# A change to a kernel

A Trainium2 kernel in raw Bass. Each change is traced through the code before it is run; then its result is given, and at the end why.

## The inputs

From the reference program:

~~~python
kernel_name = 'mk_gnn_resnorm_d1_gnn_r8_7d9113'
_drawn_inputs = setup_inputs
def setup_inputs(seed: int=0):
    np.random.seed(seed)
    _w = jnp.asarray
    def _rec_inputs():
        import jax
        import jax.numpy as jnp
        _gk = jax.random.key(seed)
        x = -0.000202 + 1 * jax.random.normal(jax.random.fold_in(_gk, 1), (6250, 128), jnp.float32)
        src = jax.random.randint(jax.random.fold_in(_gk, 2), (100000,), 0, 6250, jnp.int32)
        dst = jax.random.randint(jax.random.fold_in(_gk, 3), (100000,), 0, 6250, jnp.int32)
        _o = jnp.argsort(dst, stable=True)
        src = src[_o]
        dst = dst[_o]
        edge_attr_10 = 0.000254407 + 0.99978 * jax.random.normal(jax.random.fold_in(_gk, 11), (100000, 10), jnp.float32)
        return (x, src, dst, edge_attr_10)
    x, src, dst, edge_attr_10 = _rec_inputs()
    def _L0_gnn_setup():
        import jax, jax.numpy as jnp
        import numpy as np
        N_NODES = 6250
        N_EDGES = 100000
        NODE_DIM = 128
        EDGE_DIM = 10
        IN_DIM = 2 * NODE_DIM + EDGE_DIM
        BN_EPS = 1e-05
        key = jax.random.key(seed)
        ks = jax.random.split(key, 8)
        h = jax.random.normal(ks[0], (N_NODES, NODE_DIM), dtype=jnp.float32)
        edge_index = jax.random.randint(ks[1], (2, N_EDGES), 0, N_NODES, dtype=jnp.int64)
        edge_feat = jax.random.normal(ks[2], (N_EDGES, EDGE_DIM), dtype=jnp.float32)
        scale = 1.0 / np.sqrt(IN_DIM)
        gate_w = jax.random.normal(ks[3], (IN_DIM, NODE_DIM), dtype=jnp.float32) * scale
        gate_b = jax.random.normal(ks[4], (NODE_DIM,), dtype=jnp.float32) * scale
        cand_w = jax.random.normal(ks[5], (IN_DIM, NODE_DIM), dtype=jnp.float32) * scale
        cand_b = jax.random.normal(ks[6], (NODE_DIM,), dtype=jnp.float32) * scale
        bn_gamma = jnp.ones((NODE_DIM,), dtype=jnp.float32)
        bn_beta = jnp.zeros((NODE_DIM,), dtype=jnp.float32)
        return {'h': h, 'edge_index': edge_index, 'edge_feat': edge_feat, 'gate_w': gate_w, 'gate_b': gate_b, 'cand_w': cand_w, 'cand_b': cand_b, 'bn_gamma': bn_gamma, 'bn_beta': bn_beta}
    _L0_gnn_all = _L0_gnn_setup()
    _L0_gnn_in = {k: v for k, v in _L0_gnn_all.items() if k in ('gate_w', 'gate_b', 'cand_w', 'cand_b', 'bn_gamma', 'bn_beta')}
    del _L0_gnn_all
    return {'x': x, 'src': src, 'dst': dst, 'edge_attr_10': edge_attr_10, 'L0_gnn_gate_w': _L0_gnn_in['gate_w'], 'L0_gnn_gate_b': _L0_gnn_in['gate_b'], 'L0_gnn_cand_w': _L0_gnn_in['cand_w'], 'L0_gnn_cand_b': _L0_gnn_in['cand_b'], 'L0_gnn_bn_gamma': _L0_gnn_in['bn_gamma'], 'L0_gnn_bn_beta': _L0_gnn_in['bn_beta']}
def setup_inputs(seed=0):
    import zlib
    import numpy as np
    out = dict(_drawn_inputs(seed))
    spreads = {'L0_gnn_bn_gamma': (1.0, 0.2), 'L0_gnn_bn_beta': (0.0, 0.1)}
    factors = {'L0_gnn_gate_b': 8.0, 'L0_gnn_cand_b': 8.0}
    for name, (base, spread) in spreads.items():
        noise = np.random.default_rng([zlib.crc32(name.encode()), seed]).standard_normal(out[name].shape)
        drawn = base * np.exp(spread * noise) if base else spread * noise
        out[name] = jnp.asarray(drawn.astype(out[name].dtype))
    for name, factor in factors.items():
        out[name] = (out[name] * factor).astype(out[name].dtype)
    return out
~~~

## The kernel

This version passes the check below. Parts that the changes do not touch are left out, as marked.

~~~python
from contextlib import ExitStack
import concourse.bass as bass
from concourse import mybir
P = 128
ALU = mybir.AluOpType
ACT = mybir.ActivationFunctionType
F32 = mybir.dt.float32
BF16 = mybir.dt.bfloat16
I32 = mybir.dt.int32
U32 = mybir.dt.uint32
AX_X = mybir.AxisListType.X
BN_EPS = 1e-5
LN_EPS = 1e-5
def gnn_kernel(nc, x, src, dst, edge_attr, gate_w, gate_b, cand_w, cand_b, gamma, beta, out):
    N, D = x.shape
    E, A = edge_attr.shape
    D2 = 2 * D
    NB = -(-N // P)
    LAST = N - (NB - 1) * P
    assert D == P and NB % 2 == 1 and NB % 7 == 0
    CH = 17
    EP = -(-E // (P * 2 * CH)) * 2 * CH
    TAIL = E - (P - 1) * EP
    assert 0 < TAIL <= EP
    STAGES = EP // CH
    STAGES1 = 8
    COLS = [(0, STAGES1 * CH), (STAGES1 * CH, EP)]
    EARLY = NB - (STAGES - STAGES1)
    assert STAGES % 2 == 0 and STAGES1 % 2 == 0 and EARLY >= 4
    K = 6 * A
    LO = K
    KR = K + 4
    DST = KR // 2 - 1
    REC = KR // 2
    assert 2 * KR == P and N < 1 << 14
    G = 4
    RING = 4
    OHR = 8
    tiles = (E + NB * (P - 1)) // P
    GROUPS = -(-tiles // (G * OHR)) * OHR
    T = GROUPS * G
    ITERS = GROUPS // OHR
    GROWS = G * P
    SPARE = T * P
    assert EP - TAIL <= P
    GH = G.bit_length() - 1
    FILL = 8
    FROWS = T // FILL
    NCH = 7
    CB = NB // NCH
    CW = CB * D
    PE_BLOCKS = 16
    PE_SQUARES = 24
    LN_LAG = 5
    ACT_OUT = 5
    with ExitStack() as ctx:
        def sb(name, shape, dt=F32):
            return ctx.enter_context(nc.sbuf_tensor(name, shape, dt))
        def psum(name, shape, dt=F32):
            return ctx.enter_context(nc.psum_tensor(name, shape, dt))
        def sem(name):
            return ctx.enter_context(nc.semaphore(name))
        records = nc.dram_tensor("records", [SPARE + GROWS * P // G, REC], F32, kind="Internal").ap()
        dst_table = nc.dram_tensor("dst_table", [NB * P, D2], F32, kind="Internal").ap()
        ident = sb("ident", [P, P])
# ... lines 66 to 69 left out
        tile_iota = sb("tile_iota", [NB, T])
        w_src = sb("w_src", [P, D2])
        w_dst = sb("w_dst", [P, D2])
        w_edge = sb("w_edge", [A, D2])
        bias_row = sb("bias_row", [1, D2])
        w_parts = sb("w_parts", [A, 3, D2], BF16)
        w_stack = sb("w_stack", [P, 2, D2], BF16)
        ident_bf = sb("ident_bf", [P, P], BF16)
        minus_ident = sb("minus_ident", [P, P], BF16)
        gamma_row = sb("gamma_row", [1, D2])
        gb = sb("gb", [P, D2])
        ranking = sb("ranking", [P, 7 * EP])
        def rank_buf(k, dt=F32):
            return ranking[:, k * EP:(k + 1) * EP] if dt is F32 else ranking[:, k * EP:(k + 1) * EP].bitcast(dt)
        src_i, dst_i, lo_i, row_i = (rank_buf(k, I32) for k in range(4))
        lo_f, pos, spare = (rank_buf(k) for k in (4, 5, 6))
        hi_f = sb("hi_f", [P, EP], BF16)
        count = sb("count", [P, NB])
        first = sb("first", [P, NB])
        total_f = sb("total_f", [NB, 1])
        total_i = sb("total_i", [NB, 1], I32)
        block_tiles = sb("block_tiles", [NB, 1])
        block_end = sb("block_end", [NB, 1])
        tiles_below = sb("tiles_below", [NB, NB])
        begun = sb("begun", [NB, T])
        tile_block = sb("tile_block", [1, GROUPS, G])
        BITS = (NB - 1).bit_length()
        assert BITS * G <= 24
        packed = sb("packed", [1, GROUPS])
        group_blocks = sb("group_blocks", [1, GROUPS], I32)
        stage = sb("stage", [P, 2, CH, REC])
        stage_bf = stage[:, :, :, :].bitcast(BF16)
        stage_row = sb("stage_row", [P, 2, CH], I32)
        x_in = sb("x_in", [P, RING, D])
        x_t = sb("x_t", [P, 2, D])
        src_parts = sb("src_parts", [P, NB * 3 * D2], BF16)
        dst_out = sb("dst_out", [P, RING, D2])
        shared = sb("shared", [P, EP * A])
        attr = shared[:, :].rearrange("p (t a) -> p t a", a=A)
        rec = sb("rec", [P, RING, G, REC])
        rec_bf = rec[:, :, :, :].bitcast(BF16)
        assert RING * G * D2 + G * P <= 7 * EP
        hot_t = ranking[:, 7 * EP - G * P:].bitcast(BF16).rearrange("p (b n) -> p b n", b=2)
        dst_rows = ranking[:, 0:RING * G * D2].rearrange("p (r j d) -> p r j d", r=RING, j=G)
        hot = sb("hot", [P, OHR, G * P])
        assert FROWS * REC + 2 * D2 <= OHR * G * P
        fill = hot[:, :, :].rearrange("p u n -> p (u n)")[:, 0:FROWS * REC].rearrange("p (r c) -> p r c", c=REC)
        src_rest = hot[:, :, :].rearrange("p u n -> p (u n)")[:, OHR * G * P - 2 * D2:].rearrange("p (b d) -> p b d", b=2)
        attr_t = sb("attr_t", [P, 2, G // 2 * P], BF16)
        GW = G * D2
        z = shared[:, 0:2 * GW].rearrange("p (s w) -> p s w", s=2)
        neg = shared[:, 2 * GW:4 * GW].rearrange("p (s w) -> p s w", s=2)
        parts = shared[:, 4 * GW:6 * GW].rearrange("p (s w) -> p s w", s=2)
        message = shared[:, 6 * GW:7 * GW].rearrange("p (s w) -> p s w", s=2)
# ... lines 124 to 129 left out
        BUF = (0, 1, 0, 1, 0, 1, 2)
# ... lines 131 to 144 left out
        z_ps = psum("z_ps", [P, 2, GW])
# ... lines 146 to 148 left out
        def src_ps(b):
            return z_ps[:, b, 0:D2]
        def dst_ps(b):
            return z_ps[:, b, 512:512 + D2]
        def src_part(nb, k):
            return src_parts[:, bass.ds(nb * (3 * D2) + k * D2, D2)]
        S = {}
        def mk(*names):
            for n in names:
                S[n] = sem(n)
            return [S[n] for n in names]
        (src_loaded, dst_loaded, attr_loaded, weights_loaded, consts_ready, gate_turned) = mk(
            "src_loaded", "dst_loaded", "attr_loaded", "weights_loaded", "consts_ready", "gate_turned")
        (cleared, src_split, counted, rows_ready, base_ps, base_step) = mk(
            "cleared", "src_split", "counted", "rows_ready", "base_ps", "base_step")
        (packing, filled, taken_up, tile_blocks_ready, gb_ps, gb_ready) = mk(
            "packing", "filled", "taken_up", "tile_blocks_ready", "gb_ps", "gb_ready")
        scattered = [sem(f"scattered{i}") for i in range(2)]
        x_loaded = [sem(f"x_loaded{i}") for i in range(RING)]
        dst_stored = [sem(f"dst_stored{i}") for i in range(RING)]
        late_x_loaded = [sem(f"late_x_loaded{i}") for i in range(2)]
        late_dst_stored = [sem(f"late_dst_stored{i}") for i in range(2)]
        (x_turned, x_t_ready, maps_done, src_read, dst_read, rest_ready, middle_ready, low_ready) = mk(
            "x_turned", "x_t_ready", "maps_done", "src_read", "dst_read", "rest_ready", "middle_ready", "low_ready")
        (eq_done, scan_done, placed, idents_ready, w_cleared, w_split, w_stacked, attr_ps_ready, parts_staged) = mk(
            "eq_done", "scan_done", "placed", "idents_ready", "w_cleared", "w_split", "w_stacked", "attr_ps_ready", "parts_staged")
        rec_loaded = [sem(f"rec_loaded{i}") for i in range(RING)]
        gathered = [sem(f"gathered{i}") for i in range(RING)]
        (hot_ready, turned, hot_t_ready, z_done, z_added, logs_ready, parts_ready, gate_ready,
         message_ready, summed, agg_added) = mk(
            "hot_ready", "turned", "hot_t_ready", "z_done", "z_added", "logs_ready", "parts_ready",
            "gate_ready", "message_ready", "summed", "agg_added")
        (xs_loaded, x_beta_ready, part_sum, col_sum, mean_ready, centered, squared, part_sq, sq_sum, var_ready,
         rstd_ready, t_ready, f_abs, f_exp, f_log, softplus_x, y_ready, stats_ready, mv_ready, f_rstd, f_shift, newton_done, node_newton_done, node_product, var_sum, scaled, f_out, act_out,
         out_stored, nstep) = mk(
            "xs_loaded", "x_beta_ready", "part_sum", "col_sum", "mean_ready", "centered", "squared", "part_sq", "sq_sum",
            "var_ready", "rstd_ready", "t_ready", "f_abs", "f_exp", "f_log", "softplus_x", "y_ready", "stats_ready",
            "mv_ready", "f_rstd", "f_shift", "newton_done", "node_newton_done", "node_product", "var_sum", "scaled", "f_out", "act_out", "out_stored", "nstep")
        def newton_step(eng, engine, r, v, q, done, count):
            engine.tensor_tensor(q, v, r, ALU.mult).then_inc(done, 1)
            eng.wait_ge(done, count + 1)
            engine.tensor_tensor(q, q, r, ALU.mult).then_inc(done, 1)
            eng.wait_ge(done, count + 2)
            engine.tensor_scalar(q, q, -0.5, 1.5, ALU.mult, ALU.add).then_inc(done, 1)
            eng.wait_ge(done, count + 3)
            engine.tensor_tensor(r, r, q, ALU.mult).then_inc(done, 1)
            eng.wait_ge(done, count + 4)
        def after(eng, semaphore, value):
            if not isinstance(value, int) or value > 0:
                eng.wait_ge(semaphore, value)
        U = OHR
        def steps(eng, lag, step, count=GROUPS, peeled=1):
            for it in range(peeled):
                for u in range(U):
                    step(it * U, u)
            if peeled < count // U:
                with eng.Fori(peeled, count // U) as it:
                    for u in range(U):
                        step(it * U, u)
            for u in range(count % U + lag):
                step(count - count % U, u)
        def live(base, u, lag, count=GROUPS):
            return not isinstance(base, int) or 0 <= base + u - lag < count
        def fills(base, u, lag, inc):
            return base * (inc // RING) + ((u - lag) // RING + 1) * inc
        def blocks_of(engine, g):
            word = nc.values_load(group_blocks[0:1, bass.ds(g, 1)], engines=(engine,), min_val=0, max_val=(1 << BITS * G) - 1,
                                  skip_runtime_bounds_check_because="each block was capped before they were packed")
            return [((word >> (BITS * j)) & ((1 << BITS) - 1)).with_bounds(min_val=0, max_val=NB - 1) for j in range(G)]
        block = ctx.enter_context(nc.Block())
        @block.sync
        def _(sp):
# ... lines 221 to 223 left out
            def load_block(base, u):
                nb, r = base + u, u % RING
                after(sp, x_turned, nb - RING + 1)
                sp.dma_start(x_in[:, r, :], x[bass.ds(nb * P, P), :]).then_inc(x_loaded[r], 16)
            def store_block(base, u):
                nb, r = base + u - 6, (u - 6) % RING
                sp.wait_ge(dst_read, nb + 1)
                sp.dma_start(dst_table[bass.ds(nb * P, P), :], dst_out[:, r, :]).then_inc(dst_stored[r], 16)
            def blocks_step(base, u):
                if live(base, u, 0, EARLY):
                    load_block(base, u)
                if live(base, u, 6, EARLY):
                    store_block(base, u)
                if base == 0 and u == 5:
                    sp.wait_ge(cleared, 4)
                    sp.dma_start(shared[0:P - 1, :], edge_attr[0:(P - 1) * EP, :].rearrange("(p t) a -> p (t a)", t=EP)).then_inc(attr_loaded, 16)
                    sp.dma_start(shared[P - 1:P, 0:TAIL * A], edge_attr[(P - 1) * EP:E, :].rearrange("(p t) a -> p (t a)", p=1)).then_inc(attr_loaded, 16)
                    sp.dma_start(dst_i[0:P - 1, :], dst[0:(P - 1) * EP].rearrange("(p t) -> p t", t=EP)).then_inc(dst_loaded, 16)
                    sp.dma_start(dst_i[P - 1:P, 0:TAIL], dst[(P - 1) * EP:E].rearrange("(p t) -> p t", p=1)).then_inc(dst_loaded, 16)
# ... lines 243 to 248 left out
            def late_load(i, h, rows=P):
                nb = i * 2 + (EARLY + h)
                sp.wait_ge(x_turned, nb - 1)
                sp.dma_start(x_in[0:rows, h, :], x[bass.ds(nb * P, rows), :]).then_inc(late_x_loaded[h], 16)
            def late_store(i, h):
                nb = i * 2 + (EARLY + h)
                sp.wait_ge(dst_read, nb + 1)
                sp.dma_start(dst_table[bass.ds(nb * P, P), :], dst_out[:, h, :]).then_inc(late_dst_stored[h], 16)
            LATE = (NB - EARLY) // 2
            sp.wait_ge(x_turned, EARLY)
# ... lines 259 to 272 left out
            def load_records(base, u):
                g, r = base + u, u % RING
                after(sp, z_added, g - RING + 1)
                sp.dma_start(rec[:, r, :, :].rearrange("p j c -> p (j c)"),
                             rec_in[bass.ds(g, 1)].rearrange("g p w -> (g p) w")).then_inc(rec_loaded[r], 16)
            steps(sp, 0, load_records)
            sp.wait_ge(z_done, GROUPS)
            sp.dma_start(xs[:, 0:(NB - 1) * D].rearrange("p (b d) -> p b d", d=D),
                         x[0:(NB - 1) * P, :].rearrange("(b p) d -> p b d", p=P)).then_inc(xs_loaded, 16)
# ... lines 282 to 291 left out
        def _(pool):
            pool.iota(node_iota[:, :], pattern=[[1, P]], base=0, channel_multiplier=0,
                      allow_small_or_imprecise_dtypes=True).then_inc(consts_ready, 1)
            pool.iota(tile_iota[:, :], pattern=[[1, T]], base=0, channel_multiplier=0,
                      allow_small_or_imprecise_dtypes=True).then_inc(consts_ready, 1)
            pool.iota(pos[:, :], pattern=[[1, EP]], base=SPARE - TAIL, channel_multiplier=0,
                      allow_small_or_imprecise_dtypes=True).then_inc(consts_ready, 1)
            pool.memset(ones[:, :], 1.0).then_inc(consts_ready, 1)
            pool.memset(stage_bf[:, :, :, LO + 1:LO + 2], 0.0).then_inc(consts_ready, 1)
# ... lines 301 to 318 left out
            def split_table(base, u):
                s = base + u
                if live(base, u, 2, EARLY):
                    pool.wait_ge(src_read, s - 1)
                    pool.tensor_tensor(src_rest[:, u % 2, :], src_rest[:, u % 2, :], src_part(s - 2, 0), ALU.subtract).then_inc(rest_ready, 1)
                if live(base, u, 3, EARLY):
                    pool.wait_ge(middle_ready, s - 2)
                    pool.tensor_tensor(src_part(s - 3, 2), src_rest[:, (u - 3) % 2, :], src_part(s - 3, 1), ALU.subtract).then_inc(low_ready, 1)
# ... lines 327 to 336 left out
            def gather(g, r, it):
                pool.wait_ge(rec_loaded[r], it)
                pool.sem_inc(taken_up, 1)
                for j in range(G):
                    pool.indirect_dma_start(
                        out=dst_rows[:, r, j, :], out_offset=None, in_=dst_table,
                        in_offset=bass.IndirectOffsetOnAxis(ap=rec[:, r, j, DST:DST + 1].bitcast(I32), axis=0),
                    ).then_inc(gathered[r], 16)
            for r in range(RING):
                pool.wait_ge(dst_stored[r], 16 * ((EARLY - r - 1) // RING + 1))
# ... lines 347 to 351 left out
            def chunk(a, c):
                return a[:, c * CW:(c + 1) * CW]
            def node_scales(c):
                nodes = slice(c * CB, (c + 1) * CB)
                pool.wait_ge(mv_ready, 2 * c + 2)
                pool.wait_ge(f_rstd, 2 * c + 2)
                newton_step(pool, nc.gpsimd, node_rstd[:, nodes], node_var[:, nodes], node_newton[:, nodes], node_newton_done, 4 * c)
                pool.tensor_tensor(node_shift[:, nodes], node_mv[:, nodes, 0], node_rstd[:, nodes], ALU.mult).then_inc(node_product, 1)
                pool.wait_ge(node_product, c + 1)
                pool.tensor_scalar(node_shift[:, nodes], node_shift[:, nodes], -1.0, None, ALU.mult).then_inc(f_shift, 1)
            pool.wait_ge(xs_loaded, 32)
            pool.wait_ge(gb_ready, 1)
            for c in range(NCH):
                pool.tensor_tensor(chunk(x_beta, c).rearrange("p (b d) -> p b d", d=D), chunk(xs, c).rearrange("p (b d) -> p b d", d=D),
                                   gb[:, D:D2].unsqueeze(1).to_broadcast([P, CB, D]), ALU.add).then_inc(x_beta_ready, 1)
            for c in range(NCH):
                pool.wait_ge(f_log, c + 1)
                pool.tensor_tensor(chunk(sq, c), chunk(sq, c), chunk(xs, c), ALU.add).then_inc(softplus_x, 1)
                if c >= LN_LAG:
                    node_scales(c - LN_LAG)
# ... lines 372 to 374 left out
        def _(act):
# ... lines 376 to 381 left out
            act.dma_start(gamma_row[:, 0:D], gamma.rearrange("(a d) -> a d", a=1)).then_inc(weights_loaded, 16)
            act.dma_start(gamma_row[:, D:D2], beta.rearrange("(a d) -> a d", a=1)).then_inc(weights_loaded, 16)
            act.wait_ge(weights_loaded, 160)
            for w in (w_src, w_dst, w_edge, bias_row):
                nc.scalar.activation(w[:, 0:D], w[:, 0:D], ACT.Copy, scale=-1.0).then_inc(gate_turned, 1)
            act.wait_ge(cleared, 3)
            rec_fill = records[0:SPARE, :].rearrange("(i p r) c -> i p (r c)", p=P, r=FROWS)
            for i in range(FILL):
                act.dma_start(rec_fill[i], fill[:, :, :].rearrange("p r c -> p (r c)")).then_inc(filled, 16)
            def evacuate(base, u):
                s = base + u
                if live(base, u, 0, EARLY):
                    b = u % 2
                    act.wait_ge(x_turned, s + 1)
                    after(act, maps_done, s - 1)
                    nc.scalar.copy(x_t[:, b, :], sum_ps[:, b, 0:P]).then_inc(x_t_ready, 1)
                if live(base, u, 2, EARLY):
                    nb, b, r = s - 2, u % 2, (u - 2) % RING
                    act.wait_ge(maps_done, s - 1)
                    after(act, low_ready, s - 3)
                    nc.scalar.copy(src_rest[:, b, :], src_ps(b))
                    nc.scalar.copy(src_part(nb, 0), src_ps(b)).then_inc(src_read, 1)
                    if live(base, u, 2 + RING, EARLY + RING):
                        act.wait_ge(dst_stored[r], fills(base, u, 2 + RING, 16))
                    nc.scalar.copy(dst_out[:, r, :], dst_ps(b)).then_inc(dst_read, 1)
                if live(base, u, 3, EARLY):
                    act.wait_ge(rest_ready, s - 2)
                    nc.scalar.copy(src_part(s - 3, 1), src_rest[:, (u - 3) % 2, :]).then_inc(middle_ready, 1)
            steps(act, 3, evacuate, EARLY)
            act.wait_ge(dst_loaded, 32)
# ... lines 412 to 414 left out
                def part(first, copies, value):
                    act.wait_ge(attr_ps_ready, value)
                    nc.scalar.copy(stage_bf[:, h, :, first * A:(first + copies) * A].rearrange("p t (k a) -> p t k a", a=A),
                                   (attr_ps, hot_ps)[h][:, 0:CH * A].rearrange("p (t a) -> p t a", a=A).unsqueeze(2)
                                   .to_broadcast([P, CH, copies, A])).then_inc(parts_staged, 1)
# ... lines 420 to 425 left out
            def late_block(i, h, rows=P):
                nb = i * 2 + (EARLY - STAGES1 + h)
                act.wait_ge(x_turned, nb + 1)
                act.wait_ge(maps_done, nb)
                nc.scalar.copy(x_t[:, h, 0:rows], sum_ps[:, h, 0:rows]).then_inc(x_t_ready, 1)
                act.wait_ge(maps_done, nb + 1)
                act.wait_ge(low_ready, nb)
                nc.scalar.copy(src_rest[:, h, :], src_ps(h))
                nc.scalar.copy(src_part(nb, 0), src_ps(h)).then_inc(src_read, 1)
                after(act, late_dst_stored[h], i * 16 - STAGES1 // 2 * 16)
                nc.scalar.copy(dst_out[:, h, :], dst_ps(h)).then_inc(dst_read, 1)
                act.wait_ge(rest_ready, nb + 1)
                nc.scalar.copy(src_part(nb, 1), src_rest[:, h, :]).then_inc(middle_ready, 1)
            act.wait_ge(rows_ready, 1)
            for k in range(STAGES1):
                stage_columns(k * CH, k % 2, k // 2)
            act.wait_ge(rows_ready, 2)
            for r in range(RING):
                act.wait_ge(dst_stored[r], 16 * ((EARLY - r - 1) // RING + 1))
            def later_stages(i, last=P):
                for h in range(2):
                    stage_columns(i * (2 * CH) + h * CH, h, i)
                    late_block(i, h, last if h else P)
            later_stages(STAGES1 // 2)
            with act.Fori(STAGES1 // 2 + 1, STAGES // 2 - 1) as i:
                later_stages(i)
            later_stages(STAGES // 2 - 1, LAST)
            nc.scalar.preload_act_table_set("natural_log_exp_and_others")
            def step(base, u):
                s = base + u
                b = (u - 1) % 2
                def log_part(n, to, source, function, **scaling):
                    if live(base, u, 3):
                        act.wait_ge(*((logs_ready, s * 3 + (n - 9)) if n else (z_added, s - 2)))
                        nc.scalar.activation(to[:, b, :], source[:, b, :], function, **scaling).then_inc(logs_ready, 1)
                if live(base, u, 3):
                    after(act, parts_ready, s - 4)
                log_part(0, neg, z, ACT.Abs)
                if live(base, u, 1):
                    act.wait_ge(turned, s)
                    after(act, z_done, s - 2)
                    nc.scalar.copy(hot_t[:, b, :], hot_ps[:, :])
                log_part(1, neg, neg, ACT.Exp, scale=-1.0)
                if live(base, u, 1):
                    nc.scalar.copy(attr_t[:, b, :], attr_ps[:, 0:G // 2 * P]).then_inc(hot_t_ready, 1)
                log_part(2, neg, neg, ACT.Ln, bias=1.0)
                if live(base, u, 4):
                    b = (u - 4) % 2
                    act.wait_ge(parts_ready, s - 3)
                    gate = parts[:, b, :].rearrange("p (j d) -> p j d", d=D2)[:, :, 0:D]
                    nc.scalar.activation(gate, gate, ACT.Exp, scale=-1.0).then_inc(gate_ready, 1)
            steps(act, 4, step)
            for c in range(NCH):
                act.wait_ge(centered, c + 1)
                if c == 0:
                    act.wait_ge(col_sum, 1)
                nc.scalar.activation(sq[:, c * CW:(c + 1) * CW], agg[:, c * CW:(c + 1) * CW], ACT.Square).then_inc(squared, 1)
            act.wait_ge(var_ready, 1)
            nc.scalar.activation(rstd[:, :], var, ACT.Ln).then_inc(rstd_ready, 1)
            act.wait_ge(rstd_ready, 1)
            nc.scalar.activation(rstd[:, :], rstd[:, :], ACT.Exp, scale=-0.5).then_inc(rstd_ready, 1)
            act.wait_ge(sq_sum, 1)
            act.wait_ge(part_sq, 1)
            for c in range(NCH + LN_LAG + 1):
                if c < NCH:
                    part = sq[:, c * CW:(c + 1) * CW]
                    act.wait_ge(t_ready, c + 1)
                    nc.scalar.activation(part, agg[:, c * CW:(c + 1) * CW], ACT.Abs).then_inc(f_abs, 1)
                    act.wait_ge(f_abs, c + 1)
                    nc.scalar.activation(part, part, ACT.Exp, scale=-1.0).then_inc(f_exp, 1)
                    act.wait_ge(f_exp, c + 1)
                    nc.scalar.activation(part, part, ACT.Ln, bias=1.0).then_inc(f_log, 1)
                d = c - LN_LAG
                if 0 <= d < NCH:
# ... lines 500 to 502 left out
                    act.wait_ge(f_rstd, 2 * d + 1)
                    nc.scalar.activation(nodes, nodes, ACT.Exp, scale=-0.5).then_inc(f_rstd, 1)
                if 1 <= d:
                    act.wait_ge(f_shift, d)
# ... lines 507 to 512 left out
        def _(dve):
# ... lines 514 to 526 left out
            def count_seven(b0):
                for k in range(7):
                    b = b0 + k
                    after(dve, counted, b - 1 if k else b)
                    v.tensor_scalar(eqb[:, BUF[k], :], hi_f[:, :], node_iota[:, bass.ds(b, 1)], 0.0, ALU.is_equal, ALU.add,
                                    accum_out=count[:, bass.ds(b, 1)]).then_inc(counted, 1)
            count_seven(0)
            with dve.Fori(1, NB // 7) as i:
                count_seven(i * 7)
            v.tensor_scalar(lo_i[:, :], src_i[:, :], P - 1, None, ALU.bitwise_and).then_inc(src_split, 1)
            v.tensor_copy(ident_bf[:, :], ident[:, :]).then_inc(idents_ready, 1)
            v.tensor_scalar(minus_ident[:, :], ident[:, :], -1.0, None, ALU.mult).then_inc(idents_ready, 1)
            dve.wait_ge(src_split, 3)
            v.tensor_copy(lo_f[:, :], lo_i[:, :]).then_inc(src_split, 1)
            dve.wait_ge(base_ps, 1)
            v.tensor_scalar(total_f[:, :], attr_ps[0:NB, NB:NB + 1], float(P - 1), None, ALU.add).then_inc(base_step, 1)
            dve.wait_ge(base_step, 1)
            v.tensor_copy(total_i[:, :], total_f[:, :]).then_inc(base_step, 1)
# ... lines 545 to 550 left out
            dve.wait_ge(base_ps, 2)
            v.tensor_scalar(first[:, :], attr_ps[:, 256:256 + NB], float(P), -1.0, ALU.mult, ALU.add).then_inc(base_step, 1)
            v.tensor_copy(block_end[:, :], attr_ps[0:NB, 256 + NB:257 + NB]).then_inc(base_step, 1)
            dve.wait_ge(base_step, 7)
            v.tensor_tensor(first[:, :], first[:, :], attr_ps[:, 0:NB], ALU.add).then_inc(base_step, 1)
            v.tensor_scalar(begun[:, :], tile_iota[:, :], block_end[:, 0:1], None, ALU.is_ge).then_inc(base_step, 1)
            dve.wait_ge(base_step, 9)
            for n, (t0, t1) in enumerate(COLS):
                w = t1 - t0
                def equal(b, k):
                    v.tensor_scalar(eq[:, k, t0:t1], hi_f[:, t0:t1], node_iota[:, bass.ds(b, 1)], None,
                                    ALU.is_equal).then_inc(eq_done, 1)
                def place_seven(b0):
                    for k in range(7):
                        b, m = b0 + k, BUF[k]
                        dve.wait_ge(eq_done, b + (n * (NB + 1) + 1))
                        v.tensor_tensor_scan(cum[:, m, t0:t1], eq[:, m, t0:t1], eq[:, m, t0:t1], first[:, bass.ds(b, 1)],
                                             ALU.add, ALU.bypass).then_inc(scan_done, 1)
                        after(dve, placed, b + n * NB)
                        equal(b + 1, BUF[(k + 1) % 7])
                        dve.wait_ge(scan_done, b + (n * NB + 1))
                        v.tensor_scalar(first[:, bass.ds(b, 1)], cum[:, m, t1 - 1:t1], 0.0, None, ALU.add)
                        v.copy_predicated(pos[:, t0:t1], eq[:, m, t0:t1], cum[:, m, t0:t1]).then_inc(placed, 1)
# ... lines 574 to 593 left out
                if n == 1:
# ... lines 595 to 599 left out
                    for k, j in enumerate(range(G - 2, -1, -1)):
                        dve.wait_ge(packing, k + 1)
                        v.scalar_tensor_tensor(out=packed[:, :], in0=acc, scalar=float(1 << BITS), in1=tile_block[:, :, j],
                                               op0=ALU.mult, op1=ALU.add).then_inc(packing, 1)
                        acc = packed[:, :]
                    dve.wait_ge(packing, G)
                    v.tensor_copy(group_blocks[:, :], packed[:, :]).then_inc(tile_blocks_ready, 1)
                    dve.wait_ge(gb_ps, 1)
                    v.tensor_copy(gb[:, :], sum_ps[:, 0, 0:D2]).then_inc(gb_ready, 1)
            with dve.Fori(0, (NB - EARLY) // 2) as i:
                for h in range(2):
                    nb = i * 2 + (EARLY + h)
                    dve.wait_ge(src_read, nb + 1)
                    v.tensor_tensor(src_rest[:, h, :], src_rest[:, h, :], src_part(nb, 0), ALU.subtract).then_inc(rest_ready, 1)
                    dve.wait_ge(middle_ready, nb + 1)
                    v.tensor_tensor(src_part(nb, 2), src_rest[:, h, :], src_part(nb, 1), ALU.subtract).then_inc(low_ready, 1)
            def step(base, u):
                s = base + u
                if live(base, u, 7):
                    at = blocks_of(mybir.EngineType.DVE, s - 7)
                def add_sum(j):
                    if live(base, u, 7):
                        if j == 0:
                            dve.wait_ge(summed, s - 6)
                        else:
                            dve.wait_ge(agg_added, (s - 7) * G + j)
                        part = agg[:, bass.ds(at[j] * D, D)]
                        v.tensor_tensor(part, part, sum_ps[:, (u - 7) % 2, j * D:(j + 1) * D], ALU.add).then_inc(agg_added, 1)
                if live(base, u, 3):
                    r, b = (u - 3) % RING, (u - 3) % 2
                    dve.wait_ge(gathered[r], fills(base, u, 3, 16 * G))
                    dve.wait_ge(z_done, s - 2)
                    after(dve, parts_ready, s - 4)
                    v.tensor_tensor(z[:, b, :], z_ps[:, b, :], dst_rows[:, r, :, :].rearrange("p j d -> p (j d)"),
                                    ALU.add).then_inc(z_added, 1)
                if live(base, u, 7):
                    after(dve, agg_added, (s - 7) * G)
                add_sum(0)
                if live(base, u, 0):
                    r = u % RING
                    dve.wait_ge(rec_loaded[r], fills(base, u, 0, 16))
                    after(dve, summed, s - OHR + 1)
                    v.tensor_tensor(hot[:, u, :].rearrange("p (j n) -> p j n", n=P),
                                    node_iota[:, :].unsqueeze(1).to_broadcast([P, G, P]),
                                    rec_bf[:, r, :, LO:LO + 1].to_broadcast([P, G, P]), ALU.is_equal).then_inc(hot_ready, 1)
                add_sum(1)
                if live(base, u, 4):
                    b = (u - 4) % 2
                    dve.wait_ge(logs_ready, s * 3 - 9)
                    after(dve, message_ready, s - 5)
                    v.scalar_tensor_tensor(out=parts[:, b, :], in0=z[:, b, :], scalar=0.0, in1=neg[:, b, :], op0=ALU.max,
                                           op1=ALU.add).then_inc(parts_ready, 1)
                add_sum(2)
                if live(base, u, 5):
                    b = (u - 5) % 2
                    dve.wait_ge(gate_ready, s - 4)
                    after(dve, summed, s - 6)
                    halves = parts[:, b, :].rearrange("p (j d) -> p j d", d=D2)
                    v.tensor_tensor(message[:, b, :].rearrange("p (j d) -> p j d", d=D), halves[:, :, 0:D],
                                    halves[:, :, D:D2], ALU.mult).then_inc(message_ready, 1)
                add_sum(3)
            steps(dve, 7, step)
            def blocks(a, c):
                return a[:, c * CW:(c + 1) * CW].rearrange("p (b d) -> p b d", d=D)
            def over_blocks(a, b0, b1):
                return a[:, b0 * D:b1 * D].rearrange("p (b d) -> p d b", d=D)
            def every_block(a):
                return a.unsqueeze(1).to_broadcast([P, CB, D])
            dve.wait_ge(agg_added, T)
            v.tensor_reduce(rstd[:, :], over_blocks(agg, PE_BLOCKS, NB), AX_X, ALU.add).then_inc(part_sum, 1)
            dve.wait_ge(col_sum, 1)
            v.tensor_reduce(mean[:, :], sum_ps[:, 0, :].rearrange("p (c f) -> p f c", f=D), AX_X, ALU.add).then_inc(mean_ready, 1)
            dve.wait_ge(mean_ready, 1)
            v.tensor_scalar(mean[:, :], mean[:, :], 1.0 / N, None, ALU.mult).then_inc(mean_ready, 1)
# ... lines 674 to 676 left out
            dve.wait_ge(squared, NCH)
            v.tensor_reduce(mean[:, :], over_blocks(sq, PE_SQUARES, NB - 1), AX_X, ALU.add).then_inc(part_sq, 1)
            dve.wait_ge(sq_sum, 1)
            v.tensor_reduce(rstd[:, :], sum_ps[:, 1, :].rearrange("p (c f) -> p f c", f=D), AX_X, ALU.add).then_inc(var_sum, 1)
            dve.wait_ge(var_sum, 1)
            v.tensor_scalar(var, rstd[:, :], 1.0 / N, BN_EPS, ALU.mult, ALU.add).then_inc(var_ready, 1)
            dve.wait_ge(rstd_ready, 2)
            dve.wait_ge(var_ready, 1)
# ... lines 685 to 687 left out
            for c in range(NCH + 1):
# ... lines 689 to 691 left out
                if c > 0:
                    a = blocks(agg, c - 1)
                    dve.wait_ge(scaled, c)
                    dve.wait_ge(x_beta_ready, c)
                    v.tensor_tensor(a, a, blocks(x_beta, c - 1), ALU.add).then_inc(t_ready, 1)
            for c in range(NCH + 2):
                if c < NCH:
                    nodes = slice(c * CB, (c + 1) * CB)
                    dve.wait_ge(softplus_x, c + 1)
                    v.scalar_tensor_tensor(out=blocks(agg, c), in0=blocks(agg, c), scalar=0.0, in1=blocks(sq, c), op0=ALU.max,
                                           op1=ALU.add).then_inc(y_ready, 1)
                    dve.wait_ge(y_ready, c + 1)
                    for b in range(c * CB, (c + 1) * CB):
# ... lines 705 to 710 left out
                    dve.wait_ge(mv_ready, 2 * c + 1)
                    v.tensor_scalar(node_var[:, nodes], node_mv[:, nodes, 1], LN_EPS, None, ALU.add).then_inc(mv_ready, 1)
                if c > 1:
                    d = c - 2
# ... lines 715 to 720 left out
        def _(pe):
            def tables(base, u):
                s = base + u
                if live(base, u, 0, EARLY):
                    r, b = u % RING, u % 2
                    pe.wait_ge(x_loaded[r], fills(base, u, 0, 16))
                    after(pe, x_t_ready, s - 1)
                    pe.transpose(sum_ps[:, b, 0:P], x_in[:, r, :], ident[:, :]).then_inc(x_turned, 1)
                if live(base, u, 1, EARLY):
                    b = (u - 1) % 2
# ... lines 731 to 734 left out
                    pe.matmul(src_ps(b), ones[0:1, :], bias_row[:, :], start=False, stop=True)
                    pe.matmul(dst_ps(b), x_t[:, b, :], w_dst[:, :], start=True, stop=True).then_inc(maps_done, 1)
            def ranks_start():
                pe.wait_ge(counted, NB)
                pe.matmul(attr_ps[:, 0:NB], below[:, :], count[:, :], start=True, stop=True)
                pe.matmul(attr_ps[0:NB, NB:NB + 1], count[:, :], ones[:, 0:1], start=True, stop=True).then_inc(base_ps, 1)
                pe.wait_ge(base_step, 5)
                pe.matmul(attr_ps[:, 256:256 + NB], ones[0:NB, :], tiles_below[:, :], start=True, stop=True)
                pe.matmul(attr_ps[0:NB, 256 + NB:257 + NB], upto[0:NB, 0:NB], block_tiles[:, :], start=True, stop=True).then_inc(base_ps, 1)
            def early_tables(base, u):
                if base == 0 and u == RING:
                    ranks_start()
                tables(base, u)
# ... lines 748 to 770 left out
            def late_tables(i, h, rows=P):
                nb = i * 2 + (EARLY - STAGES1 + h)
                pe.wait_ge(late_x_loaded[h], i * 16 - (STAGES1 // 2 - 1) * 16)
                pe.transpose(sum_ps[:, h, 0:rows], x_in[0:rows, h, :], ident[0:rows, 0:rows]).then_inc(x_turned, 1)
                pe.wait_ge(x_t_ready, nb + 1)
                pe.wait_ge(src_read, nb)
                pe.wait_ge(dst_read, nb)
                pe.matmul(src_ps(h), x_t[:, h, :], w_src[:, :], start=True, stop=False)
                pe.matmul(src_ps(h), ones[0:1, :], bias_row[:, :], start=False, stop=True)
                pe.matmul(dst_ps(h), x_t[:, h, :], w_dst[:, :], start=True, stop=True).then_inc(maps_done, 1)
            pe.wait_ge(idents_ready, 2)
            pe.wait_ge(attr_loaded, 32)
            for k in range(STAGES1):
                split_columns(k % 2, k // 2)
            pe.wait_ge(tile_blocks_ready, 1)
            pe.matmul(sum_ps[:, 0, 0:D2], ones[0:1, :], gamma_row[:, :], start=True, stop=True).then_inc(gb_ps, 1)
            pe.wait_ge(gb_ready, 1)
            def later_stages(i, last=P):
                for h in range(2):
                    split_columns(h, i)
                    late_tables(i, h, last if h else P)
            with pe.Fori(STAGES1 // 2, STAGES // 2 - 1) as i:
                later_stages(i)
            later_stages(STAGES // 2 - 1, LAST)
            pe.wait_ge(low_ready, NB)
            pe.wait_ge(w_stacked, 192)
            def step(base, u):
                s = base + u
                if live(base, u, 2):
                    at = blocks_of(mybir.EngineType.PE, s - 2)
                if live(base, u, 1):
                    pe.wait_ge(hot_ready, s)
                    after(pe, hot_t_ready, s - 1)
                    for j in range(G):
                        pe.transpose(hot_ps[:, j * P:(j + 1) * P], hot[:, (u - 1) % OHR, j * P:(j + 1) * P], ident[:, :])
                    for k in range(G // 2):
                        mm = pe.matmul(attr_ps[:, k * P:(k + 1) * P], rec_bf[:, (u - 1) % RING, 2 * k:2 * k + 2, :].rearrange("p j v -> p (j v)"), ident_bf[:, :],
                                       start=True, stop=True)
                    mm.then_inc(turned, 1)
                if live(base, u, 2):
                    b = (u - 2) % 2
                    pe.wait_ge(hot_t_ready, s - 1)
                    after(pe, z_added, s - 3)
                    for j in range(G):
                        to = z_ps[:, b, j * D2:(j + 1) * D2]
                        pe.matmul(to, attr_t[:, b, j // 2 * P:(j // 2 + 1) * P], w_stack[:, j % 2, :], start=True, stop=False)
                        for k in range(3):
                            mm = pe.matmul(to, hot_t[:, b, j * P:(j + 1) * P],
                                           src_parts[:, bass.ds(at[j] * (3 * D2) + k * D2, D2)], start=False, stop=k == 2)
                    mm.then_inc(z_done, 1)
                if live(base, u, 6):
                    pe.wait_ge(message_ready, s - 5)
                    after(pe, agg_added, (s - 7) * G)
                    o, b = (u - 6) % OHR, (u - 6) % 2
                    for j in range(G):
                        mm = pe.matmul(sum_ps[:, b, j * D:(j + 1) * D], hot[:, o, j * P:(j + 1) * P],
                                       message[:, b, j * D:(j + 1) * D], start=True, stop=True)
                    mm.then_inc(summed, 1)
            steps(pe, 6, step)
            def node_sums(a, blocks, to, chunk_ready=None):
                for c in range(blocks // G):
                    if chunk_ready is not None:
                        pe.wait_ge(chunk_ready, -(-(c + 1) * G // CB))
                    pe.matmul(to, ones[:, :], a[:, c * G * D:(c + 1) * G * D], start=c == 0, stop=False)
            pe.wait_ge(agg_added, T)
            node_sums(agg, PE_BLOCKS, sum_ps[:, 0, :])
            pe.wait_ge(part_sum, 1)
            pe.matmul(sum_ps[:, 0, 0:D], ones[:, :], rstd[:, :], start=False, stop=True).then_inc(col_sum, 1)
            node_sums(sq, PE_SQUARES, sum_ps[:, 1, :], squared)
            pe.wait_ge(squared, NCH)
            pe.matmul(sum_ps[:, 1, 0:D], ones[0:LAST, :], sq[0:LAST, (NB - 1) * D:NB * D], start=False, stop=False)
            pe.wait_ge(part_sq, 1)
            pe.matmul(sum_ps[:, 1, 0:D], ones[:, :], mean[:, :], start=False, stop=True).then_inc(sq_sum, 1)
_INS = ['x', 'src', 'dst', 'edge_attr_10', 'L0_gnn_gate_w', 'L0_gnn_gate_b', 'L0_gnn_cand_w', 'L0_gnn_cand_b',
        'L0_gnn_bn_gamma', 'L0_gnn_bn_beta']
def kernel(**inputs):
# ... lines 847 to 852 left out
    for name in _INS:
        a = _np.ascontiguousarray(inputs[name])
        arrays[f"in_{name}_dram"] = a
        args.append(nc.dram_tensor(f"in_{name}_dram", a.shape, _mybir.dt.from_np(a.dtype), kind="ExternalInput").ap())
    shape = tuple(inputs['x'].shape)
    args.append(nc.dram_tensor("out_0_dram", shape, _mybir.dt.float32, kind="ExternalOutput").ap())
# ... lines 859 to 862 left out
~~~

## The check

Each version is built for the chip and then run in the instruction-level simulator with its race detector on. The run must end, and the outputs must be finite and agree with the reference within bounds. A version can fail by a data race, a semaphore race, a deadlock, NaN or inf, wrong values, a read of memory that it has not written, or a refusal by the build. The simulator fills memory that was never written with NaN and refuses most reads of bytes that still belong to an earlier tile. The race detector takes semaphore waits and drains, with what follows from them, as order. Queue order serves between TensorE's matmuls and transposes, except in the row-tile case below; on another engine it does not order a compute instruction's write after an earlier compute instruction's read, whatever the distance. It also counts as data races, when nothing orders them, two engines on one PSUM bank and 32-partition quadrant, reads included; two matmuls from different row tiles of one tiling mode into one bank and quadrant; and two Pool instructions in which different Q7 cores both read or both write the same 16 partitions, the cores being counted from each operand's start partition. A wait on an engine's compute instruction covers its earlier compute instructions. Most reads of SBUF or PSUM bytes last written under another tensor's name are refused, padding included.

## Change 1, to the kernel above

~~~diff
--- before.py
+++ after.py
@@ -93,6 +93,7 @@
         tiles_below = sb("tiles_below", [NB, NB])
         begun = sb("begun", [NB, T])
         tile_block = sb("tile_block", [1, GROUPS, G])
+        LAST_Z = slice((G - 1) * D2, G * D2)
         BITS = (NB - 1).bit_length()
         assert BITS * G <= 24
         packed = sb("packed", [1, GROUPS])
@@ -174,9 +175,9 @@
             "eq_done", "scan_done", "placed", "idents_ready", "w_cleared", "w_split", "w_stacked", "attr_ps_ready", "parts_staged")
         rec_loaded = [sem(f"rec_loaded{i}") for i in range(RING)]
         gathered = [sem(f"gathered{i}") for i in range(RING)]
-        (hot_ready, turned, hot_t_ready, z_done, z_added, logs_ready, parts_ready, gate_ready,
+        (hot_ready, turned, hot_t_ready, z_done, z_full, last_z_copied, z_added, logs_ready, parts_ready, gate_ready,
          message_ready, summed, agg_added) = mk(
-            "hot_ready", "turned", "hot_t_ready", "z_done", "z_added", "logs_ready", "parts_ready",
+            "hot_ready", "turned", "hot_t_ready", "z_done", "z_full", "last_z_copied", "z_added", "logs_ready", "parts_ready",
             "gate_ready", "message_ready", "summed", "agg_added")
         (xs_loaded, x_beta_ready, part_sum, col_sum, mean_ready, centered, squared, part_sq, sq_sum, var_ready,
          rstd_ready, t_ready, f_abs, f_exp, f_log, softplus_x, y_ready, stats_ready, mv_ready, f_rstd, f_shift, newton_done, node_newton_done, node_product, var_sum, scaled, f_out, act_out,
@@ -456,24 +457,25 @@
                 b = (u - 1) % 2
                 def log_part(n, to, source, function, **scaling):
                     if live(base, u, 3):
-                        act.wait_ge(*((logs_ready, s * 3 + (n - 9)) if n else (z_added, s - 2)))
+                        act.wait_ge(*((logs_ready, s * 3 + (n - 9)) if n else (last_z_copied, s - 2)))
                         nc.scalar.activation(to[:, b, :], source[:, b, :], function, **scaling).then_inc(logs_ready, 1)
                 if live(base, u, 3):
                     after(act, parts_ready, s - 4)
-                log_part(0, neg, z, ACT.Abs)
+                    act.wait_ge(z_added, s - 2)
+                    nc.scalar.copy(z[:, b, LAST_Z], z_ps[:, b, LAST_Z]).then_inc(last_z_copied, 1)
                 if live(base, u, 1):
                     act.wait_ge(turned, s)
                     after(act, z_done, s - 2)
                     nc.scalar.copy(hot_t[:, b, :], hot_ps[:, :])
-                log_part(1, neg, neg, ACT.Exp, scale=-1.0)
+                log_part(0, neg, z, ACT.Abs)
                 if live(base, u, 1):
                     nc.scalar.copy(attr_t[:, b, :], attr_ps[:, 0:G // 2 * P]).then_inc(hot_t_ready, 1)
+                log_part(1, neg, neg, ACT.Exp, scale=-1.0)
+                if live(base, u, 4):
+                    act.wait_ge(parts_ready, s - 3)
+                    gate = parts[:, (u - 4) % 2, :].rearrange("p (j d) -> p j d", d=D2)[:, :, 0:D]
+                    nc.scalar.activation(gate, gate, ACT.Exp, scale=-1.0).then_inc(gate_ready, 1)
                 log_part(2, neg, neg, ACT.Ln, bias=1.0)
-                if live(base, u, 4):
-                    b = (u - 4) % 2
-                    act.wait_ge(parts_ready, s - 3)
-                    gate = parts[:, b, :].rearrange("p (j d) -> p j d", d=D2)[:, :, 0:D]
-                    nc.scalar.activation(gate, gate, ACT.Exp, scale=-1.0).then_inc(gate_ready, 1)
             steps(act, 4, step)
             for c in range(NCH):
                 act.wait_ge(centered, c + 1)
@@ -628,10 +630,10 @@
                 if live(base, u, 3):
                     r, b = (u - 3) % RING, (u - 3) % 2
                     dve.wait_ge(gathered[r], fills(base, u, 3, 16 * G))
-                    dve.wait_ge(z_done, s - 2)
+                    dve.wait_ge(z_full, s - 2)
                     after(dve, parts_ready, s - 4)
-                    v.tensor_tensor(z[:, b, :], z_ps[:, b, :], dst_rows[:, r, :, :].rearrange("p j d -> p (j d)"),
-                                    ALU.add).then_inc(z_added, 1)
+                    v.tensor_tensor(z[:, b, 0:(G - 1) * D2], z_ps[:, b, 0:(G - 1) * D2],
+                                    dst_rows[:, r, 0:G - 1, :].rearrange("p j d -> p (j d)"), ALU.add).then_inc(z_added, 1)
                 if live(base, u, 7):
                     after(dve, agg_added, (s - 7) * G)
                 add_sum(0)
@@ -807,16 +809,22 @@
                         mm = pe.matmul(attr_ps[:, k * P:(k + 1) * P], rec_bf[:, (u - 1) % RING, 2 * k:2 * k + 2, :].rearrange("p j v -> p (j v)"), ident_bf[:, :],
                                        start=True, stop=True)
                     mm.then_inc(turned, 1)
+                if live(base, u, 3):
+                    b, r = (u - 3) % 2, (u - 3) % RING
+                    pe.wait_ge(gathered[r], fills(base, u, 3, 16 * G))
+                    pe.matmul(z_ps[:, b, LAST_Z], ident[:, :], dst_rows[:, r, G - 1, :], start=False, stop=True).then_inc(z_full, 1)
                 if live(base, u, 2):
                     b = (u - 2) % 2
                     pe.wait_ge(hot_t_ready, s - 1)
                     after(pe, z_added, s - 3)
+                    after(pe, last_z_copied, s - 3)
                     for j in range(G):
                         to = z_ps[:, b, j * D2:(j + 1) * D2]
                         pe.matmul(to, attr_t[:, b, j // 2 * P:(j // 2 + 1) * P], w_stack[:, j % 2, :], start=True, stop=False)
                         for k in range(3):
                             mm = pe.matmul(to, hot_t[:, b, j * P:(j + 1) * P],
-                                           src_parts[:, bass.ds(at[j] * (3 * D2) + k * D2, D2)], start=False, stop=k == 2)
+                                           src_parts[:, bass.ds(at[j] * (3 * D2) + k * D2, D2)], start=False,
+                                           stop=k == 2 and j < G - 1)
                     mm.then_inc(z_done, 1)
                 if live(base, u, 6):
                     pe.wait_ge(message_ready, s - 5)
~~~

### Trace

**Step 1. The hunks, in order.**
- H1: adds `LAST_Z = slice((G - 1) * D2, G * D2)`, columns 768:1024 with G=4, D2=256.
- H2: adds semaphores `z_full` and `last_z_copied`.
- H3 (ACT step): adds a copy `z_ps[:, b, LAST_Z]` → `z[:, b, LAST_Z]` behind `z_added`, raising `last_z_copied`. Abs now waits on `last_z_copied`. Abs, Exp, Ln and the gate Exp are reordered.
- H4 (DVE step): waits on `z_full` in place of `z_done`, and adds only columns 0:768 of `z_ps` and `dst_rows[:, r, 0:3, :]`.
- H5 (PE step): adds a lag-3 matmul `ident × dst_rows[:, r, 3, :]` into `z_ps[:, b, LAST_Z]` with `start=False`, behind `gathered[r]`, raising `z_full`. The lag-2 block also waits on `last_z_copied`. The j=3 group loses its `stop`.

**Step 2. Sizes.** EP = ceil(100000/4352)·34 = 782. tiles = (100000+49·127)//128 = 829, GROUPS = 26·8 = 208. `z_ps` is [128, 2, 1024] fp32, 4 KiB per buffer. If it starts on a bank boundary, j=0,1 fill one bank of a buffer and j=2,3 the other. Two more semaphores are small growth against the 256 on the core, of which some are reserved. No memory is added.

**Step 3. Does the late matmul accumulate rather than overwrite?** For group g, the lag-2 block at s=g+2 issues j=0..3, each opening with `start=True`. The Trainium skill, page "PSUM — Partial Sum Buffer", states that a first matmul clears the written-bits of its whole bank, and that a matmul without that flag adds where the bit is set.
- j=3's start clears the bank of columns 512:1024 and then sets the bits on 768:1024. Columns 512:768 keep their data.
- Between that and the new matmul, PE issues the lag-6 block of step g+2 (`sum_ps`) and the lag-1 block of step g+3 (`hot_ps`, `attr_ps`). These are separate tensors; the allocations of all but `z_ps` are left out.
- At s=g+3 the lag-3 block stands before the lag-2 block, and that block writes buffer (g+1)%2, the other pair of banks.

The bits on 768:1024 are still set, so the matmul adds identᵀ·rows = `dst_rows[:, r, 3, :]`, which is the term DVE no longer adds. The group's `stop` moves onto this matmul.

**Step 4. Operand legality.** `ident` is fp32 [128,128], and `dst_rows` is an fp32 SBUF view of `ranking` with 256 contiguous columns. The output is 256 fp32 columns inside one bank. Both dtypes match, and all 128 rows are used, so there is no row tiling. The group mixes bf16 matmuls with one fp32 matmul; the bits are per fp32 column of PSUM and do not depend on the input dtype. The ACT copy reads PSUM and writes SBUF, both open to ScalarE.

**Step 5. Does PE read `dst_rows` after it lands?** `fills(base, u, 3, 64)` = base·16 + ((u−3)//4+1)·64.
- base 0, u=3: g=0, r=0, value 64.
- base 8, u=0: g=5, r=1, value 128+0 = 128, the second fill of slot 1.
- base 208, u=2: g=207, r=3, value 3328+0 = 52·64, the 52nd fill.

All three match four DMAs of 16 per fill.

**Step 6. Can the gather for g+4 overwrite slot r under PE's read?** The gather waits on `rec_loaded[r]`, and its load is behind `after(sp, z_added, g - RING + 1)`, so for g+4 it needs `z_added` ≥ g+1. DVE raises that only after `dve.wait_ge(z_full, s - 2)`, with s=g+3 giving g+1, the completion of the new matmul. The same chain keeps the next increments of `gathered[r]` behind PE's wait, so value 64·n is met by one set of DMAs only. The call site of `gather` is left out.

**Step 7. Is `rec` still protected now that DVE drops `z_done`?** `z_full` for g comes from a matmul issued after the lag-1 reads of `rec_bf` for g and the lag-2 matmuls of g. A wait on an engine's compute instruction covers its earlier compute instructions, so `z_full` ≥ g+1 implies `z_done` ≥ g+1.

**Step 8. PSUM bank of columns 512:1024, three engines.**
- PE → DVE: ordered by `z_full`.
- DVE reads 512:768 and ACT reads 768:1024 of the same bank. `act.wait_ge(z_added, s - 2)` puts ACT after DVE: at s=3 the value is 1, group 0. ACT's `b = (u - 1) % 2` equals (u−3)%2.
- ACT → next PE write: group g+2 at s=g+4 waits for `last_z_copied` ≥ s−3 = g+1 and `z_added` ≥ g+1. At s=4 both are 1, for group 0. At s=209, g+2=207 needs 206.
- The late matmul of g+2 follows these waits in PE order.

Every pair of engines on the bank is separated by a semaphore.

**Step 9. SBUF `z[:, b, LAST_Z]`, a new writer.** Its earlier readers are those of group g−2: DVE's `parts` op and ACT's Abs. `after(act, parts_ready, s - 4)` asks for g−1 increments, which is `parts` of g−2. That op waited for `logs_ready` ≥ 3(g−2)+3, and this covers the Abs. Both reads are closed.
- Abs of g waits for `last_z_copied` ≥ s−2 = g+1, which follows `z_added` ≥ g+1, so all 1024 columns are written under `shared` before the read.
- DVE's `parts` reads `z` after `logs_ready` ≥ 3g+3, downstream of the copy.
- First use: the bytes held `attr`, and the copy comes after DVE's first `z_added`, so it inherits that ordering.

**Step 10. Reordered ACT instructions.** `logs_ready` still counts Abs, Exp, Ln at three per step: at s=3, Exp waits for 1 and Ln for 2. The write of `neg[b]` by Abs remains behind `parts_ready` ≥ s−4. The gate uses `(u - 4) % 2` inline, so `b` seen by the Ln closure stays (u−1)%2. The gate keeps its wait `parts_ready` ≥ s−3. The `hot_t` and `attr_t` copies keep their waits and their relative order.

**Step 11. Is there a cycle?**
- PE lag-3 at s needs gather g=s−3, which needs `z_added` of s−7, raised at DVE step s−4.
- PE lag-2 at s needs `last_z_copied` ≥ s−3 and `hot_t_ready` ≥ s−1, both from ACT step s−1.
- ACT step s needs `z_added` ≥ s−2 from the first op of DVE step s. That needs `z_full` from PE step s, issued after PE's lag-1 wait `hot_t_ready` ≥ s−1, again ACT step s−1.
- ACT's gate at s needs `parts` from DVE step s, which needs `logs_ready` ≥ 3s−9, completed by Ln of ACT step s−1. Earlier in that DVE step stand waits on `summed` ≥ s−6 (PE step s−1) and `parts_ready` ≥ s−4 (its own step s−1).
- PE lag-6 at s needs `message_ready` ≥ s−5 from DVE step s−1.

Each edge points to an earlier step or an earlier position, so progress holds.

**Step 12. Tails.** PE runs u=0..5 at base 208, and lag 3 is live for u ≤ 2, bringing `z_full` to 208. DVE's last wait is s=210, value 208. ACT's `last_z_copied` also reaches 208. `sp.wait_ge(z_done, GROUPS)` guards the `xs` load; the layout of `xs` is left out. If it lay over `dst_rows`, DVE's later reads in the earlier version would have been equally uncovered by `z_done`; the printed lines show no overlap.

**Step 13. Forecast.** No fault was found in values, banks, counts or progress. The riskiest new access is ACT's read of `z_ps[:, b, LAST_Z]` in the bank DVE also reads. It is closed by `act.wait_ge(z_added, s - 2)` before it and `after(pe, last_z_copied, s - 3)` after it. The version is expected to pass.

Verdict before the run: it passes the check (chance of passing: 85 in 100).

### Result

The version passed the check.

## Why change 1 passed

A near version failed with a data race:

~~~text
PsumBankConflict: PSUM bank conflict (core 0): Activation READ(z_ps) and the earlier DVE READ(z_ps) both use PSUM bank 1, partitions 0-31, and nothing orders them: the earlier instruction is DVE instruction #562 and engine Activation is only synchronized with DVE instructions through #561.
Prior Instruction I-2118 : DVE TensorTensor wait:S[z_full]>=1 out=[dt.float32@shared_set:[[7820, 128], [1, 768]]] in=[dt.float32@z_ps_set:[[2048, 128], [1, 768]], dt.float32@ranking_set:[[5474, 128], [1, 768]]] op=AluOpType.add  update:S[z_added]++1
[cut]
~~~

From that version to this one:

~~~diff
--- before.py
+++ after.py
@@ -458,25 +458,23 @@
                 def log_part(n, to, source, function, **scaling):
                     if live(base, u, 3):
-                        act.wait_ge(*((logs_ready, s * 3 + (n - 9)) if n else (z_added, s - 2)))
+                        act.wait_ge(*((logs_ready, s * 3 + (n - 9)) if n else (last_z_copied, s - 2)))
                         nc.scalar.activation(to[:, b, :], source[:, b, :], function, **scaling).then_inc(logs_ready, 1)
                 if live(base, u, 3):
                     after(act, parts_ready, s - 4)
-                    act.wait_ge(z_full, s - 2)
+                    act.wait_ge(z_added, s - 2)
                     nc.scalar.copy(z[:, b, LAST_Z], z_ps[:, b, LAST_Z]).then_inc(last_z_copied, 1)
-                    act.wait_ge(last_z_copied, s - 2)
-                log_part(0, neg, z, ACT.Abs)
                 if live(base, u, 1):
                     act.wait_ge(turned, s)
                     after(act, z_done, s - 2)
                     nc.scalar.copy(hot_t[:, b, :], hot_ps[:, :])
-                log_part(1, neg, neg, ACT.Exp, scale=-1.0)
+                log_part(0, neg, z, ACT.Abs)
                 if live(base, u, 1):
                     nc.scalar.copy(attr_t[:, b, :], attr_ps[:, 0:G // 2 * P]).then_inc(hot_t_ready, 1)
+                log_part(1, neg, neg, ACT.Exp, scale=-1.0)
+                if live(base, u, 4):
+                    act.wait_ge(parts_ready, s - 3)
+                    gate = parts[:, (u - 4) % 2, :].rearrange("p (j d) -> p j d", d=D2)[:, :, 0:D]
+                    nc.scalar.activation(gate, gate, ACT.Exp, scale=-1.0).then_inc(gate_ready, 1)
                 log_part(2, neg, neg, ACT.Ln, bias=1.0)
-                if live(base, u, 4):
-                    b = (u - 4) % 2
-                    act.wait_ge(parts_ready, s - 3)
-                    gate = parts[:, b, :].rearrange("p (j d) -> p j d", d=D2)[:, :, 0:D]
-                    nc.scalar.activation(gate, gate, ACT.Exp, scale=-1.0).then_inc(gate_ready, 1)
             steps(act, 4, step)
             for c in range(NCH):
~~~

The riskiest place is the PSUM bank that holds columns 512:1024 of each `z_ps` buffer. DVE reads columns 0:768 and ScalarE now reads `LAST_Z`, 768:1024. The columns are disjoint, but 512:768 and 768:1024 lie in one 2 KiB bank.

The deciding rule is in the Trainium skill, page "PSUM — Partial Sum Buffer": two engines on one bank and quadrant collide, read against read included, even on disjoint columns. The message applies the same rule.

The near version put `act.wait_ge(z_full, s - 2)` before the copy. DVE's add waits on that same value, so one matmul released both readers with no order between them. The message names DVE's add (I-2118, `wait:S[z_full]>=1`, 768 columns, group 0) and an Activation read of `z_ps` in bank 1. The record of that read is cut from the message; in the printed loop the only ScalarE read of `z_ps` is the `LAST_Z` copy. The near version's wait on `z_added` stood only before Abs, after the copy.

This version has `act.wait_ge(z_added, s - 2)` before the copy, so ScalarE reads only after DVE's add has completed. Abs waits on `last_z_copied`, which covers both writers of `z`. `after(pe, last_z_copied, s - 3)` holds back the next TensorE write to that buffer. In the kernel before the change, DVE alone read `z_ps` in this loop. A run on the chip: not run.

The trace in hindsight. Step 8 decided it: it saw DVE and ScalarE on one bank and named `act.wait_ge(z_added, s - 2)`, the line the near version lacked before its copy. 

The message agrees with step 2's bank assumption for the simulator: group 0 conflicts in bank 1, which fits `z_ps` starting on a bank boundary, and its row lengths 7820 and 5474 confirm EP = 782.

Steps 3 (the other PSUM allocations), 6 (the call site of `gather`) and 12 (the layout of `xs`) rested on left-out lines. The pass clears these for the simulator only. Step 4's accumulation of an fp32 matmul onto bf16 ones is not run on the chip.

To carry over. When the evacuation of a PSUM buffer is split between VectorE and ScalarE, convert each engine's columns to 2 KiB banks. Where both touch one bank and quadrant, check that one reader waits on the other's completion, not merely on the matmul that releases both.
